# Post-layernorm transformer block: multi-query rotary attention and ternary-weight gated feed-forward

A Trainium2 kernel in Tile, and a series of changes to it. Each change is traced through the code, then its result is given.

The kernel walks 64 steps of batch `b`, head group block `c` and key block `t`, with row maxima found six steps ahead and moved into `negm` so that a matmul can subtract them before the `Exp` on the scalar engine. `scores` fills `es`, `weigh` accumulates the context in `acc` and copies it to `ctxT`, and `normalize` divides by a denominator that batch 0 accumulates on the tensor engine and later batches sum into `s.total` on GpSimd. Projections, the output projection and the feed-forward are generators that `Fill` draws from between steps, each yield naming a length and a negative one marking an open accumulation. The ternary weights are made by `quantize`, one stage per step, and kept in DRAM tiles. Every matmul and transpose is held in program order, tiles take slots from tagged pools at their first write, and semaphores follow from the tracked reads and writes.

## The reference

~~~python
import numpy as np
import jax
import jax.numpy as jnp
def _softmax(x, axis=-1):
    return jax.nn.softmax(x, axis=axis)
def _gelu(x):
    return jax.nn.gelu(x, approximate=True)
def _silu(x):
    return jax.nn.silu(x)
def _sigmoid(x):
    return jax.nn.sigmoid(x)
def _layernorm(x, axis=-1, eps=1e-05):
    m = jnp.mean(x, axis=axis, keepdims=True)
    v = jnp.var(x, axis=axis, keepdims=True)
    return (x - m) / jnp.sqrt(v + eps)
def _scatter_add(tgt, idx, src, axis=0):
    return tgt.at[idx].add(src)
def _segment_sum(src, seg, n):
    return jax.ops.segment_sum(src, seg, n)
kernel_name = 'mk_seq_postln_d1_jaxref_r4_21fde0'
def setup_inputs(seed: int=0):
    np.random.seed(seed)
    _w = jnp.asarray
    def _L0_attn_setup():
        import jax, jax.numpy as jnp
        import numpy as np
        D_MODEL = 512
        NUM_HEADS = 16
        HEAD_DIM = D_MODEL // NUM_HEADS
        def _rotary(x, head_dim):
            T = x.shape[-2]
            pos = jnp.arange(T, dtype=jnp.float32)[:, None]
            dim = jnp.arange(head_dim // 2, dtype=jnp.float32)[None, :]
            angle = pos * (1.0 / jnp.power(10000.0, 2.0 * dim / head_dim))
            cos = jnp.cos(angle)
            sin = jnp.sin(angle)
            x1 = x[..., :head_dim // 2]
            x2 = x[..., head_dim // 2:]
            return jnp.concatenate([x1 * cos - x2 * sin, x2 * cos + x1 * sin], axis=-1)
        key = jax.random.key(seed)
        ks = jax.random.split(key, 9)
        B, T, D, H, HD = (2, 512, D_MODEL, NUM_HEADS, HEAD_DIM)
        s = 1.0 / np.sqrt(D)
        return {'x': jax.random.normal(ks[0], (B, T, D), jnp.float32), 'Wq': jax.random.normal(ks[1], (D, D), jnp.float32) * s, 'bq': jnp.zeros((D,), jnp.float32), 'Wk': jax.random.normal(ks[2], (D, HD), jnp.float32) * s, 'bk': jnp.zeros((HD,), jnp.float32), 'Wv': jax.random.normal(ks[3], (D, HD), jnp.float32) * s, 'bv': jnp.zeros((HD,), jnp.float32), 'Wo': jax.random.normal(ks[4], (D, D), jnp.float32) * s, 'bo': jnp.zeros((D,), jnp.float32)}
    _L0_attn_in = _L0_attn_setup()
    def _L0_ffn_setup():
        import jax, jax.numpy as jnp
        import numpy as np
        EPS = 1e-08
        def _quantize(w):
            gamma = jnp.mean(jnp.abs(w))
            return jnp.clip(jnp.round(w / (gamma + EPS)), -1.0, 1.0)
        def _bitlinear(x, w):
            return jnp.matmul(x, _quantize(w).T)
        key = jax.random.key(seed)
        k1, k2, k3, k4 = jax.random.split(key, 4)
        d, h = (512, 1408)
        x = jax.random.normal(k1, (4, 512, d), dtype=jnp.float32)
        w1 = jax.random.normal(k2, (h, d), dtype=jnp.float32)
        w2 = jax.random.normal(k3, (h, d), dtype=jnp.float32)
        w3 = jax.random.normal(k4, (d, h), dtype=jnp.float32)
        return {'x': x, 'w1': w1, 'w2': w2, 'w3': w3}
    _L0_ffn_in = _L0_ffn_setup()
    _d = {'L0_attn_x': _L0_attn_in['x'], 'L0_attn_Wq': _L0_attn_in['Wq'], 'L0_attn_bq': _L0_attn_in['bq'], 'L0_attn_Wk': _L0_attn_in['Wk'], 'L0_attn_bk': _L0_attn_in['bk'], 'L0_attn_Wv': _L0_attn_in['Wv'], 'L0_attn_bv': _L0_attn_in['bv'], 'L0_attn_Wo': _L0_attn_in['Wo'], 'L0_attn_bo': _L0_attn_in['bo'], 'L0_ffn_w1': _L0_ffn_in['w1'], 'L0_ffn_w2': _L0_ffn_in['w2'], 'L0_ffn_w3': _L0_ffn_in['w3']}
    _x0 = _d['L0_attn_x']
    _d['L0_attn_x'] = jax.random.normal(jax.random.fold_in(jax.random.key(seed), 1), (4, 512, 512), dtype=_x0.dtype)
    del _x0
    return _d
def reference(L0_attn_x, L0_attn_Wq, L0_attn_bq, L0_attn_Wk, L0_attn_bk, L0_attn_Wv, L0_attn_bv, L0_attn_Wo, L0_attn_bo, L0_ffn_w1, L0_ffn_w2, L0_ffn_w3):
    def _L0_attn_ref(x, Wq, bq, Wk, bk, Wv, bv, Wo, bo):
        import jax, jax.numpy as jnp
        import numpy as np
        D_MODEL = 512
        NUM_HEADS = 16
        HEAD_DIM = D_MODEL // NUM_HEADS
        def _rotary(x, head_dim):
            T = x.shape[-2]
            pos = jnp.arange(T, dtype=jnp.float32)[:, None]
            dim = jnp.arange(head_dim // 2, dtype=jnp.float32)[None, :]
            angle = pos * (1.0 / jnp.power(10000.0, 2.0 * dim / head_dim))
            cos = jnp.cos(angle)
            sin = jnp.sin(angle)
            x1 = x[..., :head_dim // 2]
            x2 = x[..., head_dim // 2:]
            return jnp.concatenate([x1 * cos - x2 * sin, x2 * cos + x1 * sin], axis=-1)
        B, T, D = x.shape
        H, HD = (NUM_HEADS, HEAD_DIM)
        q = (x @ Wq + bq).reshape(B, T, H, HD).transpose(0, 2, 1, 3)
        k = (x @ Wk + bk)[:, None]
        v = (x @ Wv + bv)[:, None]
        q = _rotary(q, HD)
        k = _rotary(k, HD)
        scores = jnp.einsum('bhqd,bhkd->bhqk', q, jnp.broadcast_to(k, (B, 1, T, HD))) / jnp.sqrt(jnp.float32(HD))
        attn = jax.nn.softmax(scores, axis=-1)
        ctx = jnp.einsum('bhqk,bhkd->bhqd', attn, jnp.broadcast_to(v, (B, 1, T, HD)))
        ctx = ctx.transpose(0, 2, 1, 3).reshape(B, T, D)
        return ctx @ Wo + bo
    def _L0_ffn_ref(x, w1, w2, w3):
        import jax, jax.numpy as jnp
        import numpy as np
        EPS = 1e-08
        def _quantize(w):
            gamma = jnp.mean(jnp.abs(w))
            return jnp.clip(jnp.round(w / (gamma + EPS)), -1.0, 1.0)
        def _bitlinear(x, w):
            return jnp.matmul(x, _quantize(w).T)
        x1 = _bitlinear(x, w1)
        x2 = _bitlinear(x, w2)
        hidden = jax.nn.sigmoid(x1) * x2
        return _bitlinear(hidden, w3)
    x = L0_attn_x
    x = _layernorm(x + _L0_attn_ref(x, L0_attn_Wq, L0_attn_bq, L0_attn_Wk, L0_attn_bk, L0_attn_Wv, L0_attn_bv, L0_attn_Wo, L0_attn_bo), axis=-1)
    x = _layernorm(x + _L0_ffn_ref(x, L0_ffn_w1, L0_ffn_w2, L0_ffn_w3), axis=-1)
    return x
_drawn_inputs = setup_inputs
def setup_inputs(seed=0):
    import zlib
    import numpy as np
    out = dict(_drawn_inputs(seed))
    spreads = {'L0_attn_bq': (0.0, 0.553),
     'L0_attn_bk': (0.0, 0.764),
     'L0_attn_bv': (0.0, 0.1),
     'L0_attn_bo': (0.0, 0.1)}
    factors = {}
    for name, (base, spread) in spreads.items():
        noise = np.random.default_rng([zlib.crc32(name.encode()), seed]).standard_normal(out[name].shape)
        drawn = base * np.exp(spread * noise) if base else spread * noise
        out[name] = jnp.asarray(drawn.astype(out[name].dtype))
    for name, factor in factors.items():
        out[name] = (out[name] * factor).astype(out[name].dtype)
    return out
~~~

## The kernel

This version passes the check below.

~~~python
from contextlib import ExitStack
import concourse.bass as bass
import concourse.tile as tile
from concourse import mybir
from concourse.bass import ts
from concourse.masks import make_identity
from concourse._compat import with_exitstack
F32 = mybir.dt.float32
F32R = mybir.dt.float32r
BF16 = mybir.dt.bfloat16
AF = mybir.ActivationFunctionType
ALU = mybir.AluOpType
AX = mybir.AxisListType
PSUM = bass.MemoryType.PSUM
DRAM = bass.MemoryType.DRAM
P = 128
HD = 32
HALF = HD // 2
LN_EPS = 1e-5
Q_EPS = 1e-8
@with_exitstack
def postln_block(
    ctx: ExitStack,
    tc: tile.TileContext,
    x: bass.AP,
    xT: bass.AP,
    wq: bass.AP,
    bq: bass.AP,
    wkv: bass.AP,
    bkv: bass.AP,
    wo: bass.AP,
    bo: bass.AP,
    wf: bass.AP,
    cos: bass.AP,
    sin: bass.AP,
    out: bass.AP,
):
    nc = tc.nc
    B, T, D = x.shape
    NC = D // P
    NT = T // P
    NF = wf.shape[1]
    NG = P // HD
    SCALE = 1.0 / float(HD) ** 0.5
    W = 512
    const = ctx.enter_context(tc.tile_pool(name="const", bufs=1))
    small = ctx.enter_context(tc.tile_pool(name="small", bufs=2))
    work = ctx.enter_context(tc.tile_pool(name="work", bufs=2))
    xp = ctx.enter_context(tc.tile_pool(name="xp", bufs=8))
    hp = ctx.enter_context(tc.tile_pool(name="hp", bufs=12))
    wp = ctx.enter_context(tc.tile_pool(name="wp", bufs=4))
    esp = ctx.enter_context(tc.tile_pool(name="esp", bufs=6))
    dram = ctx.enter_context(tc.tile_pool(name="dram", bufs=1, space=DRAM))
    ps_sc = ctx.enter_context(tc.tile_pool(name="ps_sc", bufs=2, space=PSUM))
    ps_acc = ctx.enter_context(tc.tile_pool(name="ps_acc", bufs=1, space=PSUM))
    ps_mm = ctx.enter_context(tc.tile_pool(name="ps_mm", bufs=2, space=PSUM))
    def mm(out, lhsT, rhs, start, stop):
        tc.keep_in_program_order(nc.tensor.matmul(out, lhsT=lhsT, rhs=rhs, start=start, stop=stop))
    def transpose(out, in_, identity):
        tc.keep_in_program_order(nc.tensor.transpose(out, in_, identity))
    ident = const.tile([P, P], F32, name="ident")
    make_identity(nc, ident)
    ones = const.tile([P, P], F32, name="ones")
    nc.gpsimd.memset(ones, 1.0)
    ones_r = const.tile([P, P], F32R, name="ones_r")
    nc.gpsimd.memset(ones_r.bitcast(F32), 1.0)
    eps_t = const.tile([P, 1], F32, name="eps_t")
    nc.gpsimd.memset(eps_t, LN_EPS)
    wkv_sb = const.tile([P, NC, P], F32, name="wkv_sb")
    wq_sb = const.tile([P, NC, D], F32, name="wq_sb")
    wo_sb = const.tile([P, NC, D], F32, name="wo_sb")
    bq_sb = const.tile([P, NC], F32, name="bq_sb")
    bkv_sb = const.tile([P, 1], F32, name="bkv_sb")
    bo_sb = const.tile([P, D], F32, name="bo_sb")
    cos_sb = const.tile([P, T], F32, name="cos_sb")
    sin_sb = const.tile([P, T], F32, name="sin_sb")
    class Batch:
        pass
    batches = [Batch() for _ in range(B)]
    def load_xT(b):
        batches[b].xT = work.tile([P, NC, T], F32, tag="xT", name="xT", bufs=1)
        for c in range(NC):
            nc.sync.dma_start(out=batches[b].xT[:, c, :], in_=xT[b, :, c, :])
    nc.sync.dma_start(out=wkv_sb, in_=wkv.rearrange("(c p) m -> p c m", p=P))
    load_xT(0)
    nc.sync.dma_start(out=bkv_sb, in_=bkv)
    nc.sync.dma_start(out=bq_sb, in_=bq)
    nc.sync.dma_start(out=cos_sb, in_=cos)
    nc.sync.dma_start(out=sin_sb, in_=sin)
    for c in range(NC):
        nc.sync.dma_start(out=wq_sb[:, c, :], in_=wq[ts(c, P), :])
    kept = [[dram.tile([P, W], F32R, name=f"w{m}_{f}") for f in range(NF)] for m in range(3)]
    def quantized(m):
        part = small.tile([P, NF], F32, tag="part", name="part")
        raws = []
        for f in range(NF):
            raw = hp.tile([P, W], F32, tag="h", name="raw")
            nc.sync.dma_start(out=raw, in_=wf[m, f])
            junk = small.tile([P, W], BF16, tag="junk", name="junk", bufs=1)
            nc.scalar.activation(junk, raw, AF.Abs, accum_out=part[:, f : f + 1])
            raws.append(raw)
        yield
        row = small.tile([P, 1], F32, tag="row", name="row")
        nc.vector.tensor_reduce(row, part, AX.X, ALU.add)
        pg = ps_mm.tile([P, 1], F32, tag="mm", name="pg")
        mm(pg, ones, row, True, True)
        gamma = small.tile([P, 1], F32, tag="gamma", name="gamma")
        nc.vector.tensor_scalar(gamma, pg, 1.0 / (NF * W * P), Q_EPS, ALU.mult, ALU.add)
        hi = small.tile([P, 1], F32, tag="hi", name="hi")
        lo = small.tile([P, 1], F32, tag="lo", name="lo")
        nc.vector.tensor_scalar(hi, gamma, 0.5, None, ALU.mult)
        nc.vector.tensor_scalar(lo, gamma, -0.5, None, ALU.mult)
        for f, raw in enumerate(raws):
            if f % 2 == 0:
                yield
            neg = small.tile([P, W], BF16, tag="neg", name="neg")
            (nc.gpsimd if m < 2 else nc.vector).tensor_scalar(neg, raw, lo, None, ALU.is_lt)
            q = wp.tile([P, W], F32R, tag="wg", name="q")
            nc.vector.scalar_tensor_tensor(q, raw, hi, neg, ALU.is_gt, ALU.subtract)
            nc.sync.dma_start(out=kept[m][f].bitcast(F32), in_=q.bitcast(F32))
    swap = [(i + HALF) % HD for i in range(HD)]
    def rotated(outs, src, bias, r, n, pool):
        w = work.tile([P, T], F32, tag="rot_b", name="w")
        a = work.tile([P, T], F32, tag="rot_c", name="a", bufs=1)
        if pool:
            nc.gpsimd.tensor_tensor(a[0:n], r[0:n], cos_sb[0:n], ALU.mult)
        else:
            nc.vector.scalar_tensor_tensor(a[0:n], src[0:n], bias[0:n], cos_sb[0:n], ALU.add, ALU.mult)
        nc.vector.stream_shuffle(w[0:n], r[0:n], swap)
        nc.vector.tensor_tensor(w[0:n], w[0:n], sin_sb[0:n], ALU.mult)
        for out, rows in outs:
            nc.vector.tensor_tensor(out, a[rows], w[rows], ALU.add)
    def project_in(b):
        s = batches[b]
        n = P - HD
        pk = ps_mm.tile([P, T], F32, tag="mm", name="pk")
        for c in range(NC):
            mm(pk, wkv_sb[:, c, :], s.xT[:, c, :], c == 0, c == NC - 1)
            if c == 1:
                yield -1.8
        kv = work.tile([P, T], F32, tag="rot_a", name="kv")
        nc.scalar.activation(kv, pk, AF.Identity, bias=bkv_sb)
        s.kT = work.tile([P, T], F32, tag="kT", name="kT")
        rotated(
            [(s.kT[0:n], slice(0, n)), (s.kT[n:P], slice(0, HD))], pk, bkv_sb, kv, n, b == 0
        )
        yield 1.8
        s.qT = work.tile([P, NC, T], F32, tag="qT", name="qT")
        s.q_ready = 0
        for c in range(NC):
            pq = ps_mm.tile([P, T], F32, tag="mm", name="pq")
            for d in range(NC):
                mm(pq, wq_sb[:, d, ts(c, P)], s.xT[:, d, :], d == 0, d == NC - 1)
                if d == 1:
                    yield -1.8
            r = work.tile([P, T], F32, tag="rot_a", name="r")
            nc.scalar.activation(r, pq, AF.Identity, bias=bq_sb[:, c : c + 1])
            rotated(
                [(s.qT[:, c, :], slice(0, P))], pq, bq_sb[:, c : c + 1], r, P, b == 0
            )
            if c == 0:
                pv = ps_mm.tile([P, NT, HD], F32, tag="mm", name="pv")
                for t in range(NT):
                    transpose(pv[:, t, :], kv[n:P, ts(t, P)], ident[n:P, n:P])
                s.v = work.tile([P, NT, HD], F32, tag="v", name="v")
                nc.scalar.copy(s.v, pv)
            s.q_ready = c + 1
            yield 1.8
        if b + 1 < B:
            load_xT(b + 1)
    def maxima(b, c, t):
        s = batches[b]
        assert s.q_ready > c
        if t == 0:
            s.mx[c] = small.tile([P, NG, NT], F32, tag="mx", name="mx")
        for j in range(2):
            ps = ps_sc.tile([P, 2, T], F32, tag="sc", name="ps")
            for i in range(2):
                rows = ts(2 * j + i, HD)
                mm(ps[:, i, :], s.qT[rows, c, ts(t, P)], s.kT[rows, :], True, True)
            nc.vector.tensor_reduce(s.mx[c][:, 2 * j : 2 * j + 2, t], ps, AX.X, ALU.max)
    def spread(b, c):
        s = batches[b]
        pm = ps_mm.tile([NG * NT, P], F32, tag="mm", name="pm")
        transpose(pm, s.mx[c].rearrange("p i t -> p (i t)"), ident)
        m = small.tile([NG * NT, 2, P], F32R, tag="m", name="m")
        mH, mL = m[:, 0, :], m[:, 1, :]
        nc.scalar.mul(mH, pm, -1.0)
        nc.vector.scalar_tensor_tensor(mL, pm, -1.0, mH.bitcast(F32), ALU.mult, ALU.subtract)
        s.negm[c] = work.tile([P, T], F32R, tag="negm", name="negm", bufs=3)
        rows = dram.tile([2, NG, T], F32, tag="rows", name="rows", bufs=3)
        nc.sync.dma_start(
            out=rows.rearrange("n i (t k) -> (i t) n k", k=P), in_=m.bitcast(F32)
        )
        for n in range(2):
            nc.sync.dma_start(
                out=s.negm[c].bitcast(F32).rearrange("(i r) k -> i r k", r=HD)[:, n],
                in_=rows[n],
            )
    def scores(b, c, t):
        s = batches[b]
        pss = []
        for j in range(2):
            ps = ps_sc.tile([P, 2, T], F32, tag="sc", name="ps")
            pss.append(ps)
            for i in range(2):
                rows = ts(2 * j + i, HD)
                mm(ps[:, i, :], s.kT[rows, ts(t, P)], s.qT[rows, c, :], True, False)
        for j, ps in enumerate(pss):
            for i in range(2):
                rows = slice(HD * (2 * j + i), HD * (2 * j + i) + 2)
                mm(ps[:, i, :], ones_r[rows, :], s.negm[c][rows, :], False, True)
        es = []
        for j, ps in enumerate(pss):
            e = esp.tile([P, 2, T], F32, tag="es", name="es")
            nc.scalar.activation(e, ps, AF.Exp, scale=SCALE)
            es.append(e)
        if b > 0:
            if t == 0:
                s.first = es
            elif t == 1:
                s.total = [work.tile([P, 2, T], F32, tag=f"total{j}", name="total", bufs=1) for j in range(2)]
                for j in range(2):
                    nc.gpsimd.tensor_tensor(s.total[j], s.first[j], es[j], ALU.add)
            else:
                for j in range(2):
                    nc.gpsimd.tensor_tensor(s.total[j], s.total[j], es[j], ALU.add)
        return es
    def columns(out, left, right, start, stop):
        for i in range(NG):
            mm(out[ts(i, HD), :], left, right[i // 2][:, i % 2, :], start, stop)
    def weigh(b, c, t, es):
        s = batches[b]
        if t == 0:
            s.acc = ps_acc.tile([P, T], F32, tag="acc", name="acc")
            s.ctxT[c] = work.tile([P, T], F32, tag="ctxT", name="ctxT", bufs=6)
        columns(s.acc, s.v[:, t, :], es, t == 0, t == NT - 1)
        if b == 0:
            if t == 0:
                s.den = ps_acc.tile([P, T], F32, tag="den", name="den")
            columns(s.den, ones[:, 0:HD], es, t == 0, t == NT - 1)
        if t == NT - 1:
            nc.scalar.copy(s.ctxT[c], s.acc)
    def normalize(b, c):
        s = batches[b]
        if b > 0:
            s.den = ps_acc.tile([P, T], F32, tag="den", name="den")
            columns(s.den, ones[:, 0:HD], s.total, True, True)
        rden = work.tile([P, T], F32, tag="rden", name="rden", bufs=1)
        nc.vector.reciprocal(rden, s.den)
        nc.vector.tensor_tensor(s.ctxT[c], s.ctxT[c], rden, ALU.mult)
    def layernorm(hs, mv):
        rstd = small.tile([P, NT], F32, tag="rstd", name="rstd")
        nc.scalar.activation(rstd, mv[:, :, 1], AF.Sqrt, bias=eps_t)
        nc.vector.reciprocal(rstd, rstd)
        for t, h in enumerate(hs):
            nc.vector.tensor_scalar(
                h, h, mv[:, t, 0:1], rstd[:, t : t + 1], ALU.subtract, ALU.mult
            )
    def stats(h, mv, t):
        st = small.tile([P, 6], F32, tag="st", name="st", bufs=4)
        nc.vector.bn_stats(st, h)
        nc.vector.bn_aggr(mv[:, t, :], st)
    def load_x(b):
        batches[b].x = []
        for t in range(NT):
            xt = xp.tile([P, D], F32, tag="x", name="xt")
            nc.sync.dma_start(out=xt, in_=x[b, ts(t, P), :])
            nc.gpsimd.tensor_tensor(xt, xt, bo_sb, ALU.add)
            batches[b].x.append(xt)
    def project_out(b):
        s = batches[b]
        mv = small.tile([P, NT, 2], F32, tag="mv", name="mv")
        for t in range(NT):
            po = ps_mm.tile([P, D], F32, tag="mm", name="po")
            for c in range(NC):
                mm(po, s.ctxT[c][:, ts(t, P)], wo_sb[:, c, :], c == 0, c == NC - 1)
                if c == 1:
                    yield -1.8
            nc.vector.tensor_tensor(s.x[t], s.x[t], po, ALU.add)
            stats(s.x[t], mv, t)
            if t == NT - 1:
                layernorm(s.x, mv)
            yield 1.8
    def split(head, tail, whole):
        nc.scalar.copy(head, whole)
        nc.vector.tensor_tensor(tail, whole, head.bitcast(F32), ALU.subtract)
    def feed_forward(b):
        s = batches[b]
        y = [work.tile([P, NC, T], F32R, tag=f"y{i}", name=f"y{i}", bufs=1) for i in range(2)]
        for t in range(NT):
            pt = ps_mm.tile([P, NC, P], F32, tag="mm", name="pt")
            for c in range(NC):
                transpose(pt[:, c, :], s.x[t][:, ts(c, P)], ident)
            split(y[0][:, :, ts(t, P)], y[1][:, :, ts(t, P)], pt)
            yield 0.9
        mv = small.tile([P, NT, 2], F32, tag="mv2", name="mv2")
        half = (NF + 1) // 2
        for fs in (range(half), range(half, NF)):
            h = []
            for f in fs:
                ps = []
                for m in range(2):
                    w = wp.tile([P, NC, P], F32R, tag="wg", name="wg")
                    nc.sync.dma_start(
                        out=w.bitcast(F32).rearrange("p c m -> p (c m)"),
                        in_=kept[m][f].bitcast(F32),
                    )
                    g = ps_mm.tile([P, T], F32, tag="mm", name="gu")
                    for c in range(NC):
                        for i, part in enumerate(y):
                            mm(g, w[:, c, :], part[:, c, :], c == 0 and i == 0, c == NC - 1 and i == 1)
                    ps.append(g)
                    if m == 0:
                        th = work.tile([P, T], F32, tag="th", name="th")
                        nc.scalar.activation(th, g, AF.Tanh, scale=0.5)
                        yield 1.9
                hw = work.tile([P, T], F32, tag="hw", name="hw")
                nc.vector.scalar_tensor_tensor(hw, th, 1.0, ps[1], ALU.add, ALU.mult)
                parts = [hp.tile([P, T], F32R, tag="h", name=f"h{i}") for i in range(2)]
                split(*parts, hw)
                h.append(parts)
                yield 1.9
            w3 = []
            for f in fs:
                w = wp.tile([P, W], F32R, tag="wd", name="wd", bufs=6)
                nc.sync.dma_start(out=w.bitcast(F32), in_=kept[2][f].bitcast(F32))
                w3.append(w)
            for t in range(NT):
                po = ps_mm.tile([P, D], F32, tag="mm", name="po")
                for n, w in enumerate(w3):
                    for i in range(2):
                        mm(
                            po,
                            h[n][i][:, ts(t, P)],
                            w,
                            n == 0 and i == 0,
                            n == len(w3) - 1 and i == 1,
                        )
                nc.vector.scalar_tensor_tensor(s.x[t], po, 0.5, s.x[t], ALU.mult, ALU.add)
                if fs[0]:
                    stats(s.x[t], mv, t)
                    if t == NT - 1:
                        layernorm(s.x, mv)
                        for u in range(NT):
                            nc.sync.dma_start(out=out[b, ts(u, P), :], in_=s.x[u])
                yield 0.24 * 2 * len(w3)
    def chain(*gens):
        for g in gens:
            yield from g
    class Fill:
        def __init__(self):
            self.gens, self.first, self.due, self.open = [], [], 0.0, False
        def add(self, gen):
            self.gens.append(gen)
        def add_first(self, gen):
            self.first.append(gen)
        def one(self):
            if not self.open:
                self.gens, self.first = self.first + self.gens, []
            while self.gens:
                length = next(self.gens[0], None)
                if length is not None:
                    self.open = length < 0
                    return abs(length)
                self.gens.pop(0)
            return None
        def draw(self, us):
            self.due += us
            while self.due > 0.9:
                length = self.one()
                if length is None:
                    self.due = 0.0
                    break
                self.due -= length
    weights = chain(*(quantized(m) for m in range(3)))
    def quantize(n=1):
        for _ in range(n):
            next(weights, None)
    for s in batches:
        s.negm, s.mx, s.ctxT = {}, {}, {}
    steps = [(b, c, t) for b in range(B) for c in range(NC) for t in range(NT)]
    LEAD = 6
    PER = NC * NT
    fill = Fill()
    fill.add(project_in(0))
    while not getattr(batches[0], "q_ready", 0):
        fill.one()
    quantize()
    nc.sync.dma_start(out=wo_sb, in_=wo.rearrange("(c p) m -> p c m", p=P))
    nc.sync.dma_start(out=bo_sb, in_=bo.partition_broadcast(P))
    fill.add(project_in(1))
    def find_maxima(n):
        if n >= len(steps):
            return
        b, c, t = steps[n]
        while batches[b].q_ready <= c:
            fill.one()
        maxima(*steps[n])
    for n in range(LEAD):
        find_maxima(n)
        fill.draw(1.8)
        if n == NT:
            spread(*steps[n - 1][:2])
    def feed(b):
        fill.add_first(project_out(b))
        fill.add(feed_forward(b))
    last = None
    late = []
    for n, (b, c, t) in enumerate(steps):
        if n % PER == 0:
            pace = 1.8 if b == 0 else (5.8 if b + 1 < B else 4.2)
        while late and n >= late[0][0]:
            late.pop(0)[1]()
        es = scores(b, c, t)
        if last is not None:
            weigh(*last)
        last = (b, c, t, es)
        if t == NT - 1:
            late.append((n + 2, lambda b=b, c=c: normalize(b, c)))
            if c == NC - 1:
                late.append((n + 3, lambda b=b: feed(b)))
        if c == NC // 2 and t == 0:
            load_x(b)
        fill.draw(0.4 * pace)
        find_maxima(n + LEAD)
        quantize()
        fill.draw(0.6 * pace)
        m = n + LEAD
        if m % NT == 0 and m < len(steps) + 1:
            spread(*steps[m - 1][:2])
        if c == 0 and t == 0 and 0 < b < B - 1:
            fill.add_first(project_in(b + 1))
    weigh(*last)
    fill.draw(4.0)
    fill.draw(4.0)
    for when, do in late:
        fill.draw(4.0)
        do()
    while fill.one() is not None:
        pass
def kernel(
    L0_attn_x, L0_attn_Wq, L0_attn_bq, L0_attn_Wk, L0_attn_bk, L0_attn_Wv, L0_attn_bv,
    L0_attn_Wo, L0_attn_bo, L0_ffn_w1, L0_ffn_w2, L0_ffn_w3,
):
    import numpy as np
    import concourse.bacc as bacc
    from concourse.bass_utils import run_bass_kernel_spmd
    f32 = np.float32
    B, T, D = L0_attn_x.shape
    F = L0_ffn_w1.shape[0]
    NC, NF = D // P, F // P
    pos = np.arange(T, dtype=f32)[:, None]
    dim = np.arange(HALF, dtype=f32)[None, :]
    angle = pos * (f32(1.0) / np.power(f32(10000.0), f32(2.0) * dim / f32(HD)))
    c, s = np.cos(angle).T, np.sin(angle).T
    cos = np.tile(np.concatenate([c, c]), (P // HD, 1))
    sin = np.tile(np.concatenate([-s, s]), (P // HD, 1))
    def tiles(w):
        return np.asarray(w).reshape(NF, P, NC, P).transpose(0, 3, 2, 1).reshape(NF, P, D)
    wk, wv = np.asarray(L0_attn_Wk), np.asarray(L0_attn_Wv)
    bk, bv = np.asarray(L0_attn_bk), np.asarray(L0_attn_bv)
    ins = {
        "x": L0_attn_x,
        "xT": np.asarray(L0_attn_x).reshape(B, T, NC, P).transpose(0, 3, 2, 1),
        "wq": L0_attn_Wq,
        "bq": np.asarray(L0_attn_bq).reshape(-1, P).T,
        "wkv": np.concatenate([wk, wk, wk, wv], axis=1),
        "bkv": np.concatenate([bk, bk, bk, bv])[:, None],
        "wo": L0_attn_Wo,
        "bo": L0_attn_bo,
        "wf": np.stack(
            [tiles(L0_ffn_w1), tiles(L0_ffn_w2), np.asarray(L0_ffn_w3).T.reshape(NF, P, D)]
        ),
        "cos": cos,
        "sin": sin,
    }
    nc = bacc.Bacc("TRN2", target_bir_lowering=False, num_devices=1)
    arrays, args = {}, []
    for name, a in ins.items():
        a = np.ascontiguousarray(a)
        arrays[f"in_{name}"] = a
        args.append(
            nc.dram_tensor(f"in_{name}", a.shape, mybir.dt.from_np(a.dtype), kind="ExternalInput").ap()
        )
    args.append(nc.dram_tensor("out_0", L0_attn_x.shape, F32, kind="ExternalOutput").ap())
    with tile.TileContext(nc) as tc:
        postln_block(tc, *args)
    r = run_bass_kernel_spmd(nc, [arrays], core_ids=[0])
    return r.results[0]["out_0"]
~~~

## The check

Each version is built for the chip and then run in the instruction-level simulator with its race detector on. The run must end, and the outputs must be finite and agree with the reference within bounds. A version can fail by a data race (a PSUM bank conflict among them), a semaphore race, a deadlock, NaN or inf, wrong values, a read of memory that it has not written, or a refusal by the build. The simulator fills memory that was never written with NaN and refuses most reads of bytes that still belong to an earlier tile. Tile gives a tile its slot at its first write; tiles of one tag take their slots in the order in which the code first writes them, while other ready work may be reordered; a deadlock over slots is found when the kernel is built.

## Change 1, to the kernel above

~~~diff
--- before.py
+++ after.py
@@ -47,7 +47,7 @@
     small = ctx.enter_context(tc.tile_pool(name="small", bufs=2))
     work = ctx.enter_context(tc.tile_pool(name="work", bufs=2))
     xp = ctx.enter_context(tc.tile_pool(name="xp", bufs=8))
-    hp = ctx.enter_context(tc.tile_pool(name="hp", bufs=12))
+    hp = ctx.enter_context(tc.tile_pool(name="hp", bufs=14))
     wp = ctx.enter_context(tc.tile_pool(name="wp", bufs=4))
     esp = ctx.enter_context(tc.tile_pool(name="esp", bufs=6))
     dram = ctx.enter_context(tc.tile_pool(name="dram", bufs=1, space=DRAM))
@@ -183,20 +183,19 @@
         s = batches[b]
         pm = ps_mm.tile([NG * NT, P], F32, tag="mm", name="pm")
         transpose(pm, s.mx[c].rearrange("p i t -> p (i t)"), ident)
-        m = small.tile([NG * NT, 2, P], F32R, tag="m", name="m")
-        mH, mL = m[:, 0, :], m[:, 1, :]
+        mH = small.tile([NG * NT, P], F32R, tag="mH", name="mH")
+        mL = small.tile([NG * NT, P], F32R, tag="mL", name="mL")
         nc.scalar.mul(mH, pm, -1.0)
         nc.vector.scalar_tensor_tensor(mL, pm, -1.0, mH.bitcast(F32), ALU.mult, ALU.subtract)
         s.negm[c] = work.tile([P, T], F32R, tag="negm", name="negm", bufs=3)
-        rows = dram.tile([2, NG, T], F32, tag="rows", name="rows", bufs=3)
-        nc.sync.dma_start(
-            out=rows.rearrange("n i (t k) -> (i t) n k", k=P), in_=m.bitcast(F32)
-        )
-        for n in range(2):
-            nc.sync.dma_start(
-                out=s.negm[c].bitcast(F32).rearrange("(i r) k -> i r k", r=HD)[:, n],
-                in_=rows[n],
-            )
+        for n, m in enumerate((mH, mL)):
+            for i in range(NG):
+                nc.sync.dma_start(
+                    out=s.negm[c].bitcast(F32)[HD * i + n : HD * i + n + 1, :].rearrange(
+                        "o (t k) -> o t k", k=P
+                    ),
+                    in_=m.bitcast(F32)[ts(i, NT), :],
+                )
     def scores(b, c, t):
         s = batches[b]
         pss = []
@@ -233,14 +232,15 @@
         s = batches[b]
         if t == 0:
             s.acc = ps_acc.tile([P, T], F32, tag="acc", name="acc")
-            s.ctxT[c] = work.tile([P, T], F32, tag="ctxT", name="ctxT", bufs=6)
+            if c == 0:
+                s.ctxT = work.tile([P, NC, T], F32, tag="ctxT", name="ctxT", bufs=1)
         columns(s.acc, s.v[:, t, :], es, t == 0, t == NT - 1)
         if b == 0:
             if t == 0:
                 s.den = ps_acc.tile([P, T], F32, tag="den", name="den")
             columns(s.den, ones[:, 0:HD], es, t == 0, t == NT - 1)
         if t == NT - 1:
-            nc.scalar.copy(s.ctxT[c], s.acc)
+            nc.scalar.copy(s.ctxT[:, c, :], s.acc)
     def normalize(b, c):
         s = batches[b]
         if b > 0:
@@ -248,7 +248,7 @@
             columns(s.den, ones[:, 0:HD], s.total, True, True)
         rden = work.tile([P, T], F32, tag="rden", name="rden", bufs=1)
         nc.vector.reciprocal(rden, s.den)
-        nc.vector.tensor_tensor(s.ctxT[c], s.ctxT[c], rden, ALU.mult)
+        nc.vector.tensor_tensor(s.ctxT[:, c, :], s.ctxT[:, c, :], rden, ALU.mult)
     def layernorm(hs, mv):
         rstd = small.tile([P, NT], F32, tag="rstd", name="rstd")
         nc.scalar.activation(rstd, mv[:, :, 1], AF.Sqrt, bias=eps_t)
@@ -274,7 +274,7 @@
         for t in range(NT):
             po = ps_mm.tile([P, D], F32, tag="mm", name="po")
             for c in range(NC):
-                mm(po, s.ctxT[c][:, ts(t, P)], wo_sb[:, c, :], c == 0, c == NC - 1)
+                mm(po, s.ctxT[:, c, ts(t, P)], wo_sb[:, c, :], c == 0, c == NC - 1)
                 if c == 1:
                     yield -1.8
             nc.vector.tensor_tensor(s.x[t], s.x[t], po, ALU.add)
@@ -378,7 +378,7 @@
         for _ in range(n):
             next(weights, None)
     for s in batches:
-        s.negm, s.mx, s.ctxT = {}, {}, {}
+        s.negm, s.mx = {}, {}
     steps = [(b, c, t) for b in range(B) for c in range(NC) for t in range(NT)]
     LEAD = 6
     PER = NC * NT
~~~

The change deepens `hp` to 14 buffers, copies `mH` and `mL` straight into `negm` without the DRAM `rows` tile, and keeps a batch's context in one single-buffered `ctxT` tile. Two things are to be checked: whether `project_out`'s reads of `ctxT` are issued early enough for the next batch's first copy to get the slot, and whether each DMA lands rows `ts(i, NT)` on partition `HD * i + n`.

`feed(2)` runs at step 50 and puts `project_out(2)` in front of `fill`. `project_in(3)`, 18.0 long and queued at step 32, is exhausted by then, so `find_maxima` makes no extra calls. `project_out` takes eight calls of 1.8, and the eighth issues the last two matmuls that read batch 2's `ctxT`. A draw leaves `due` no higher than 0.9. With `pace` 4.2, steps 50, 51 and 52 add 12.6, which seven calls use up, so the eighth comes after step 53's `weigh`.

Step 52's `weigh` copies `s.acc` into batch 3's `ctxT`, its first write, and waits for the one slot, held until the eighth call's matmuls. Step 53's `weigh` needs a new `acc`, whose one slot is held until that copy. Program order puts the eighth call's matmuls behind this `acc` matmul, and the circle is closed.

The copies into `negm` are in order: rows `4 * i` to `4 * i + 3` fill four runs of 128 on partition `HD * i + n`.

Verdict: it deadlocks.

Result: the version deadlocked.

~~~text
DeadlockException: Deadlock detected!
Tile xt_4020 (needed by I-4021, InstDMACopy from kernel.py::268) is waiting for a slot of tag 'x' of pool 'xp' (bufs=8); all of that tag's slots are held by xt_1759, xt_1762, xt_1765, xt_1768, xt_2908, xt_2911, xt_2914, xt_2917.
Tile wd_4408 (needed by I-4409, InstDMACopy from kernel.py::327) is waiting for a slot of tag 'wd' (without tag= or offset=, a tile's tag is its name) of pool 'wp' (bufs=6); all of that tag's slots are held by wd_3839, wd_3841, wd_3843, wd_3845, wd_3847, wd_4406.
Tile wg_4181 (needed by I-4182, InstDMACopy from kernel.py::305) is waiting for a slot of tag 'wg' (without tag= or offset=, a tile's tag is its name) of pool 'wp' (bufs=4); all of that tag's slots are held by wg_4062, wg_4106, wg_4131, wg_4164.
[cut]
~~~

## Change 2, to the kernel above

~~~diff
--- before.py
+++ after.py
@@ -54,6 +54,7 @@
     ps_sc = ctx.enter_context(tc.tile_pool(name="ps_sc", bufs=2, space=PSUM))
     ps_acc = ctx.enter_context(tc.tile_pool(name="ps_acc", bufs=1, space=PSUM))
     ps_mm = ctx.enter_context(tc.tile_pool(name="ps_mm", bufs=2, space=PSUM))
+    pin = tc.keep_in_program_order
     def mm(out, lhsT, rhs, start, stop):
         tc.keep_in_program_order(nc.tensor.matmul(out, lhsT=lhsT, rhs=rhs, start=start, stop=stop))
     def transpose(out, in_, identity):
@@ -183,20 +184,19 @@
         s = batches[b]
         pm = ps_mm.tile([NG * NT, P], F32, tag="mm", name="pm")
         transpose(pm, s.mx[c].rearrange("p i t -> p (i t)"), ident)
-        m = small.tile([NG * NT, 2, P], F32R, tag="m", name="m")
-        mH, mL = m[:, 0, :], m[:, 1, :]
+        mH = small.tile([NG * NT, P], F32R, tag="mH", name="mH")
+        mL = small.tile([NG * NT, P], F32R, tag="mL", name="mL")
         nc.scalar.mul(mH, pm, -1.0)
         nc.vector.scalar_tensor_tensor(mL, pm, -1.0, mH.bitcast(F32), ALU.mult, ALU.subtract)
         s.negm[c] = work.tile([P, T], F32R, tag="negm", name="negm", bufs=3)
-        rows = dram.tile([2, NG, T], F32, tag="rows", name="rows", bufs=3)
-        nc.sync.dma_start(
-            out=rows.rearrange("n i (t k) -> (i t) n k", k=P), in_=m.bitcast(F32)
-        )
-        for n in range(2):
-            nc.sync.dma_start(
-                out=s.negm[c].bitcast(F32).rearrange("(i r) k -> i r k", r=HD)[:, n],
-                in_=rows[n],
-            )
+        for n, m in enumerate((mH, mL)):
+            for i in range(NG):
+                nc.sync.dma_start(
+                    out=s.negm[c].bitcast(F32)[HD * i + n : HD * i + n + 1, :].rearrange(
+                        "o (t k) -> o t k", k=P
+                    ),
+                    in_=m.bitcast(F32)[ts(i, NT), :],
+                )
     def scores(b, c, t):
         s = batches[b]
         pss = []
~~~

The change splits `m` into tiles `mH` and `mL`, replaces the trip through the DRAM tile `rows` with eight direct copies into `negm`, and defines a name `pin`. Two things are to be checked: whether the `[NT, P]` source and `o t k` destination of each copy walk the same elements in the same order, and whether `scores` reads only `negm` partitions that these copies have written.

`s.mx[c].rearrange("p i t -> p (i t)")` makes row `4 * i + t` of `pm` the maxima of head `i` of block `c` and query block `t`, so `ts(i, NT)` takes the four blocks of one head. The source is 4 partitions of 128 values. The destination is partition `HD * i + n`, whose 512 values are split into 4 runs of 128. Both sides walk `t` outside and `k` inside, and the destination's step of 128 stays inside the partition's row. Query `128 * t + k` lands in its own column.

`scores` reads `slice(HD * (2 * j + i), HD * (2 * j + i) + 2)`: partitions 0, 1, 32, 33, 64, 65, 96 and 97, all 512 columns. The eight copies write those partitions, `mH` at `n` 0 and `mL` at `n` 1, over all columns.

`spread` precedes `scores` of its `c` in code: `c` 1 of batch 0 is spread in step 2 and first scored in step 4. Two tiles of 512 bytes replace one of 1,024, and `pin` only binds a name.

Verdict: it passes the check.

Result: the version passed the check.

## Change 3, on top of change 2

~~~diff
--- before.py
+++ after.py
@@ -47,14 +47,13 @@
     small = ctx.enter_context(tc.tile_pool(name="small", bufs=2))
     work = ctx.enter_context(tc.tile_pool(name="work", bufs=2))
     xp = ctx.enter_context(tc.tile_pool(name="xp", bufs=8))
-    hp = ctx.enter_context(tc.tile_pool(name="hp", bufs=12))
+    hp = ctx.enter_context(tc.tile_pool(name="hp", bufs=14))
     wp = ctx.enter_context(tc.tile_pool(name="wp", bufs=4))
     esp = ctx.enter_context(tc.tile_pool(name="esp", bufs=6))
     dram = ctx.enter_context(tc.tile_pool(name="dram", bufs=1, space=DRAM))
     ps_sc = ctx.enter_context(tc.tile_pool(name="ps_sc", bufs=2, space=PSUM))
     ps_acc = ctx.enter_context(tc.tile_pool(name="ps_acc", bufs=1, space=PSUM))
     ps_mm = ctx.enter_context(tc.tile_pool(name="ps_mm", bufs=2, space=PSUM))
-    pin = tc.keep_in_program_order
     def mm(out, lhsT, rhs, start, stop):
         tc.keep_in_program_order(nc.tensor.matmul(out, lhsT=lhsT, rhs=rhs, start=start, stop=stop))
     def transpose(out, in_, identity):
@@ -233,14 +232,15 @@
         s = batches[b]
         if t == 0:
             s.acc = ps_acc.tile([P, T], F32, tag="acc", name="acc")
-            s.ctxT[c] = work.tile([P, T], F32, tag="ctxT", name="ctxT", bufs=6)
+            if c == 0:
+                s.ctxT = work.tile([P, NC, T], F32, tag="ctxT", name="ctxT", bufs=1)
         columns(s.acc, s.v[:, t, :], es, t == 0, t == NT - 1)
         if b == 0:
             if t == 0:
                 s.den = ps_acc.tile([P, T], F32, tag="den", name="den")
             columns(s.den, ones[:, 0:HD], es, t == 0, t == NT - 1)
         if t == NT - 1:
-            nc.scalar.copy(s.ctxT[c], s.acc)
+            nc.scalar.copy(s.ctxT[:, c, :], s.acc)
     def normalize(b, c):
         s = batches[b]
         if b > 0:
@@ -248,7 +248,7 @@
             columns(s.den, ones[:, 0:HD], s.total, True, True)
         rden = work.tile([P, T], F32, tag="rden", name="rden", bufs=1)
         nc.vector.reciprocal(rden, s.den)
-        nc.vector.tensor_tensor(s.ctxT[c], s.ctxT[c], rden, ALU.mult)
+        nc.vector.tensor_tensor(s.ctxT[:, c, :], s.ctxT[:, c, :], rden, ALU.mult)
     def layernorm(hs, mv):
         rstd = small.tile([P, NT], F32, tag="rstd", name="rstd")
         nc.scalar.activation(rstd, mv[:, :, 1], AF.Sqrt, bias=eps_t)
@@ -274,7 +274,7 @@
         for t in range(NT):
             po = ps_mm.tile([P, D], F32, tag="mm", name="po")
             for c in range(NC):
-                mm(po, s.ctxT[c][:, ts(t, P)], wo_sb[:, c, :], c == 0, c == NC - 1)
+                mm(po, s.ctxT[:, c, ts(t, P)], wo_sb[:, c, :], c == 0, c == NC - 1)
                 if c == 1:
                     yield -1.8
             nc.vector.tensor_tensor(s.x[t], s.x[t], po, ALU.add)
@@ -378,7 +378,7 @@
         for _ in range(n):
             next(weights, None)
     for s in batches:
-        s.negm, s.mx, s.ctxT = {}, {}, {}
+        s.negm, s.mx = {}, {}
     steps = [(b, c, t) for b in range(B) for c in range(NC) for t in range(NT)]
     LEAD = 6
     PER = NC * NT
@@ -410,16 +410,19 @@
     for n, (b, c, t) in enumerate(steps):
         if n % PER == 0:
             pace = 1.8 if b == 0 else (5.8 if b + 1 < B else 4.2)
-        while late and n >= late[0][0]:
-            late.pop(0)[1]()
         es = scores(b, c, t)
         if last is not None:
             weigh(*last)
         last = (b, c, t, es)
+        for when, do in list(late):
+            if n >= when:
+                do()
+                late.remove((when, do))
         if t == NT - 1:
-            late.append((n + 2, lambda b=b, c=c: normalize(b, c)))
+            wait = 1 if b == 0 else 2
+            late.append((n + wait, lambda b=b, c=c: normalize(b, c)))
             if c == NC - 1:
-                late.append((n + 3, lambda b=b: feed(b)))
+                late.append((n + wait + 1, lambda b=b: feed(b)))
         if c == NC // 2 and t == 0:
             load_x(b)
         fill.draw(0.4 * pace)
~~~

The change makes `ctxT` one single-buffered tile per batch, deepens `hp` to 14, drops `pin`, and runs the `late` entries after `scores` and `weigh`, with a shorter wait for batch 0. Two things are to be checked: whether `normalize` still reads the `s.total` of its own `c`, and whether the `ctxT` slot is released by `project_out` before the next batch's first copy must have it.

In batches 1 to 3 `normalize` waits two steps and now runs after `scores`. Step `n + 2` is `t` 1 of the next `c`, where `scores` has just rebound `s.total`, so it reads the next head group's sums. That is a fault of values, which needs a run to show; a circle of slots stops the build first.

`project_in(2)` is queued at the end of step 16, and `feed(0)` runs in step 17 before any draw. `self.first` is therefore `project_in(2)`, then `project_out(0)`. `fill` was empty, so `due` starts at 0.0, and steps 17 to 20 draw 4 × 5.8 = 23.2. Ten calls of `project_in(2)` take 18.0; the remaining 5.2 buys three of the eight calls of `project_out(0)`.

Step 20's copy first writes batch 1's `ctxT` and waits for the one slot, which batch 0 holds until the eighth call. Step 21's `acc` matmul waits for the one `acc` slot, held until that copy. The five remaining calls' matmuls follow it in program order, so nothing moves.

Verdict: it deadlocks.

Result: the version deadlocked.

~~~text
DeadlockException: Deadlock detected!
Tile xt_2908 (needed by I-2909, InstDMACopy from kernel.py::268) is waiting for a slot of tag 'x' of pool 'xp' (bufs=8); all of that tag's slots are held by xt_1759, xt_1762, xt_1765, xt_1768, xt_826, xt_829, xt_832, xt_835.
Tile wd_2423 (needed by I-2424, InstDMACopy from kernel.py::327) is waiting for a slot of tag 'wd' (without tag= or offset=, a tile's tag is its name) of pool 'wp' (bufs=6); all of that tag's slots are held by wd_2032, wd_2034, wd_2036, wd_2038, wd_2040, wd_2042.
Tile wg_1809 (needed by I-1810, InstDMACopy from kernel.py::305) is waiting for a slot of tag 'wg' (without tag= or offset=, a tile's tag is its name) of pool 'wp' (bufs=4); all of that tag's slots are held by wg_1702, wg_1723, wg_1771, wg_1784.
[cut]
~~~

## Change 4, on top of change 2

~~~diff
--- before.py
+++ after.py
@@ -54,7 +54,6 @@
     ps_sc = ctx.enter_context(tc.tile_pool(name="ps_sc", bufs=2, space=PSUM))
     ps_acc = ctx.enter_context(tc.tile_pool(name="ps_acc", bufs=1, space=PSUM))
     ps_mm = ctx.enter_context(tc.tile_pool(name="ps_mm", bufs=2, space=PSUM))
-    pin = tc.keep_in_program_order
     def mm(out, lhsT, rhs, start, stop):
         tc.keep_in_program_order(nc.tensor.matmul(out, lhsT=lhsT, rhs=rhs, start=start, stop=stop))
     def transpose(out, in_, identity):
@@ -410,16 +409,19 @@
     for n, (b, c, t) in enumerate(steps):
         if n % PER == 0:
             pace = 1.8 if b == 0 else (5.8 if b + 1 < B else 4.2)
-        while late and n >= late[0][0]:
-            late.pop(0)[1]()
         es = scores(b, c, t)
         if last is not None:
             weigh(*last)
         last = (b, c, t, es)
+        for when, do in list(late):
+            if n >= when:
+                do()
+                late.remove((when, do))
         if t == NT - 1:
-            late.append((n + 2, lambda b=b, c=c: normalize(b, c)))
+            wait = 1 if b == 0 else 2
+            late.append((n + wait, lambda b=b, c=c: normalize(b, c)))
             if c == NC - 1:
-                late.append((n + 3, lambda b=b: feed(b)))
+                late.append((n + wait + 1, lambda b=b: feed(b)))
         if c == NC // 2 and t == 0:
             load_x(b)
         fill.draw(0.4 * pace)
~~~

The change drops `pin`, runs the `late` entries after `scores` and `weigh` in each step, and shortens the wait to one step for batch 0. Two things are to be checked: whether `s.den` in batch 0 is complete and not yet replaced when `normalize` reads it, and whether `s.total` in later batches still holds the sums of the `c` that `normalize` was queued for.

In batch 0, `normalize(0, c)` is queued in step `n` at `t` 3 with `wait` 1. In step `n + 1`, `weigh(*last)` first issues `weigh(0, c, 3)`: the last four matmuls into `s.den` and the copy into `s.ctxT[c]`. Then `normalize` runs. The next `s.den` is bound by `weigh(0, c + 1, 0)` in step `n + 2`, so the denominator read is complete and belongs to `c`.

In batches 1 to 3 the denominator comes from `s.total`. `normalize(b, c)` is due in step `n + 2`, which is `(b, c + 1, 1)`. That step first calls `scores(b, c + 1, 1)`, where `t == 1` binds new tiles to `s.total` and writes `s.first` plus `es` of `c + 1` into them.

`normalize` then sums these: two of four key blocks, of another head group. For `c` 0, 1 and 2 the context is multiplied by the reciprocal of the wrong sum; only `c` 3 escapes, because the following steps belong to another `Batch`. Every dependency is honoured, but on the wrong tile, so batches 1 to 3 come out wrong.

Verdict: it gives wrong values.

Result: the version gave wrong values.

~~~text
output 0 (4, 512, 512): relative error 4.481e-01 (under 2e-2 is asked for); farthest at (2, 204, 16): 2.206427812576294 for -2.116180181503296
~~~

## Change 5, on top of change 2

This one passes the check and is taken as given; some later changes start from it.

~~~diff
--- before.py
+++ after.py
@@ -54,7 +54,6 @@
     ps_sc = ctx.enter_context(tc.tile_pool(name="ps_sc", bufs=2, space=PSUM))
     ps_acc = ctx.enter_context(tc.tile_pool(name="ps_acc", bufs=1, space=PSUM))
     ps_mm = ctx.enter_context(tc.tile_pool(name="ps_mm", bufs=2, space=PSUM))
-    pin = tc.keep_in_program_order
     def mm(out, lhsT, rhs, start, stop):
         tc.keep_in_program_order(nc.tensor.matmul(out, lhsT=lhsT, rhs=rhs, start=start, stop=stop))
     def transpose(out, in_, identity):
~~~

## Change 6, to the kernel above

~~~diff
--- before.py
+++ after.py
@@ -386,7 +386,6 @@
     fill.add(project_in(0))
     while not getattr(batches[0], "q_ready", 0):
         fill.one()
-    quantize()
     nc.sync.dma_start(out=wo_sb, in_=wo.rearrange("(c p) m -> p c m", p=P))
     nc.sync.dma_start(out=bo_sb, in_=bo.partition_broadcast(P))
     fill.add(project_in(1))
~~~

The change removes the `quantize()` call made before the `wo_sb` load, so every stage of weight quantization is issued one call later. Two things are to be checked: whether every `kept[m][f]` is written in program order before `feed_forward` loads it, and whether the `raw` tiles give up their `hp` slots before `feed_forward` writes its own tiles of tag `h`.

Each `quantized(m)` yields seven times, and one call runs the tail of an `m` and the first stage of the next. `m` 0, 1 and 2 therefore finish in calls 8, 15 and 22, now in steps 7, 14 and 21. Ahead of the first `wg` load lie `project_in(2)` with 18.0, `project_out(0)` with 14.4 and the transposes with 3.6. Drawn at 5.8 a step from step 17, that load comes in step 23, and the `wd` loads, 22.8 later, in step 27. Every store to `kept[m][f]` precedes its load in code, and the tracked write orders the two.

The 11 `raw` tiles of an `m` hold 11 of 12 `hp` slots. Their last reader is the `scalar_tensor_tensor` into `q`, issued before the next `m`'s loads; `q` is freed by its store. The last are read in step 21, while `h` tiles are written from step 23 on, at most 12 to a half. The first `pg` now meets the open `pk` of batch 1: two `mm` slots hold both, and `gamma` frees one.

Verdict: it passes the check.

Result: the version passed the check.

## Change 7, on top of change 5

~~~diff
--- before.py
+++ after.py
@@ -47,13 +47,13 @@
     small = ctx.enter_context(tc.tile_pool(name="small", bufs=2))
     work = ctx.enter_context(tc.tile_pool(name="work", bufs=2))
     xp = ctx.enter_context(tc.tile_pool(name="xp", bufs=8))
-    hp = ctx.enter_context(tc.tile_pool(name="hp", bufs=12))
+    hp = ctx.enter_context(tc.tile_pool(name="hp", bufs=14))
     wp = ctx.enter_context(tc.tile_pool(name="wp", bufs=4))
     esp = ctx.enter_context(tc.tile_pool(name="esp", bufs=6))
     dram = ctx.enter_context(tc.tile_pool(name="dram", bufs=1, space=DRAM))
     ps_sc = ctx.enter_context(tc.tile_pool(name="ps_sc", bufs=2, space=PSUM))
     ps_acc = ctx.enter_context(tc.tile_pool(name="ps_acc", bufs=1, space=PSUM))
-    ps_mm = ctx.enter_context(tc.tile_pool(name="ps_mm", bufs=2, space=PSUM))
+    ps_mm = ctx.enter_context(tc.tile_pool(name="ps_mm", bufs=3, space=PSUM))
     def mm(out, lhsT, rhs, start, stop):
         tc.keep_in_program_order(nc.tensor.matmul(out, lhsT=lhsT, rhs=rhs, start=start, stop=stop))
     def transpose(out, in_, identity):
@@ -137,7 +137,7 @@
         for c in range(NC):
             mm(pk, wkv_sb[:, c, :], s.xT[:, c, :], c == 0, c == NC - 1)
             if c == 1:
-                yield -1.8
+                yield 1.8
         kv = work.tile([P, T], F32, tag="rot_a", name="kv")
         nc.scalar.activation(kv, pk, AF.Identity, bias=bkv_sb)
         s.kT = work.tile([P, T], F32, tag="kT", name="kT")
~~~

The change raises `hp` to 14 buffers and `ps_mm` to 3, and makes the yield inside the `pk` accumulation positive. Two things are to be checked: whether `ps_sc`, `ps_acc` and `ps_mm` together fit in the eight PSUM banks, and whether work that `Fill` may now place ahead of the unfinished `pk` can always obtain its slots.

A `ps_sc` tile of `[P, 2, T]` F32 is 4 KiB, two banks, and `bufs=2` makes 4 banks. `acc` and `den` take 2, and `ps_mm` with `bufs=3` takes 3: 9 banks of 8, one fault. At the second place, `project_out` set inside the `pk` sum holds one `po` at a time beside `pk`, so `mm` slots would suffice.

A third place decides. Before padding, the SBUF pools ahead of `esp` need, per partition: `const` 26,136 bytes, `small` 5,624, `work` 93,184, `xp` 16,384, `hp` 14 × 2,048 = 28,672, and `wp` 20,480. The sum is 190,480. The Trainium skill's SBUF page gives 224 KiB less 16 KiB of descriptor scratch, about 208 KiB. That leaves about 22,400.

`esp` holds six tiles of `[P, 2, T]` F32, 6 × 4,096 = 24,576 bytes, and does not fit. The line that enters `esp` stands before the one that enters `ps_mm`, and either shortage is enough for the build to refuse the version.

Verdict: the build refuses it.

Result: the version was refused by the build.

~~~text
ValueError: Not enough space for pool "esp" with 24 kb per partition, max_allocated=0 in MemoryType.SB. There was 21.4375 kb per partition left
  Pool allocated at kernel.py:52
  line 487, in kernel: postln_block(tc, *args)
~~~

## Change 8, on top of change 5

~~~diff
--- before.py
+++ after.py
@@ -183,8 +183,8 @@
         s = batches[b]
         pm = ps_mm.tile([NG * NT, P], F32, tag="mm", name="pm")
         transpose(pm, s.mx[c].rearrange("p i t -> p (i t)"), ident)
-        mH = small.tile([NG * NT, P], F32R, tag="mH", name="mH")
-        mL = small.tile([NG * NT, P], F32R, tag="mL", name="mL")
+        m = small.tile([NG * NT, 2, P], F32R, tag="m", name="m")
+        mH, mL = m[:, 0, :], m[:, 1, :]
         nc.scalar.mul(mH, pm, -1.0)
         nc.vector.scalar_tensor_tensor(mL, pm, -1.0, mH.bitcast(F32), ALU.mult, ALU.subtract)
         s.negm[c] = work.tile([P, T], F32R, tag="negm", name="negm", bufs=3)
~~~

The change makes `mH` and `mL` the two halves of one tile `m` again, while the direct copies into `negm` stay. Two things are to be checked: whether `m.bitcast(F32)[ts(i, NT), :]`, with `m` rebound by the loop, selects the rows of the intended half, and whether the scalar write of `mH` is ordered before the vector instruction that reads it and writes `mL`.

`mH` is `m[:, 0, :]` and `mL` is `m[:, 1, :]`, two views of 16 rows by 128 values. The tuple `(mH, mL)` is built before the loop rebinds `m`, so inside the loop `m` is the half that goes with `n`. `m.bitcast(F32)[ts(i, NT), :]` takes partitions `4 * i` to `4 * i + 3` and the 128 values that start at `128 * n`. F32R and F32 are both four bytes wide, so the bitcast shifts nothing. Partition `HD * i` gets the high part and `HD * i + 1` the low part, the two rows that `scores` adds.

`nc.scalar.mul` writes values 0 to 127 of each row. The `scalar_tensor_tensor` reads them through `mH.bitcast(F32)` and writes values 128 to 255. The read after the write is tracked on the tile, so the vector instruction waits for the scalar one, and the disjoint output overwrites no input. Each copy follows the write of its half. One tag of 1,024 bytes with two buffers takes the 2,048 bytes that two tags of 512 took.

Verdict: it passes the check.

Result: the version passed the check.

## Change 9, to the kernel above

~~~diff
--- before.py
+++ after.py
@@ -178,7 +178,8 @@
             for i in range(2):
                 rows = ts(2 * j + i, HD)
                 mm(ps[:, i, :], s.qT[rows, c, ts(t, P)], s.kT[rows, :], True, True)
-            nc.vector.tensor_reduce(s.mx[c][:, 2 * j : 2 * j + 2, t], ps, AX.X, ALU.max)
+            with tc.high_priority():
+                nc.vector.tensor_reduce(s.mx[c][:, 2 * j : 2 * j + 2, t], ps, AX.X, ALU.max)
     def spread(b, c):
         s = batches[b]
         pm = ps_mm.tile([NG * NT, P], F32, tag="mm", name="pm")
@@ -213,7 +214,8 @@
         es = []
         for j, ps in enumerate(pss):
             e = esp.tile([P, 2, T], F32, tag="es", name="es")
-            nc.scalar.activation(e, ps, AF.Exp, scale=SCALE)
+            with tc.high_priority():
+                nc.scalar.activation(e, ps, AF.Exp, scale=SCALE)
             es.append(e)
         if b > 0:
             if t == 0:
~~~

The change wraps the `tensor_reduce` in `maxima` and the `Exp` activation in `scores` in `tc.high_priority()`. Two things are to be checked: whether each raised instruction still waits for every matmul into its `ps` tile, and whether the new order on the vector and scalar engines leaves the slots of `sc`, `es` and `mx` obtainable alongside the matmuls kept in program order.

In `maxima` each `ps` gets two matmuls before its `tensor_reduce`. In `scores` each `ps` gets four, two with `True, False` and two with `False, True`, and the `Exp` line stands after both loops. Those writes are recorded as dependencies when the reader is traced. Priority ranks instructions that are ready, so neither reader passes a matmul into its own tile.

For slots, each tag is first written in code order, whatever the priority. An `sc` tile needs the slot of the tile two before it, whose one reader stands earlier in code. An `es` pair needs the slots of the pair three steps back; its last readers, `weigh` one step after it and the GpSimd adds, stand earlier too. The `mx` of a `c` is read last by `spread`, four steps before the second next `mx` is written.

Thus the earliest unfinished instruction in code waits only on finished ones, also on the tensor engine with its fixed order. Reading `sc` sooner frees its two slots sooner, and no circle can form.

Verdict: it passes the check.

Result: the version passed the check.
